# A change to a kernel

A Trainium2 kernel in raw Bass. Each change is traced through the code before it is run; then its result is given, and at the end why.

## The inputs

From the reference program:

~~~python
kernel_name = 'mk_flamingo_gated_d4_seqx_r8_3b4ec9'
~~~

The reference program's inputs, by name, type and shape:

~~~text
x: float32 [4, 512, 128]
ctx_1024: float32 [4, 77, 128]
mask_Bx1xSxS2_ff0: float32 [4, 1, 512, 77]
mask_1x1xSxS2_ik1: int32 [1, 1, 512, 77]
mask_Bx1x1xS2_fk0: float32 [4, 1, 1, 77]
g_xattn: float32 [4]
g_ffn: float32 [4]
L0_xattn_Wq: float32 [128, 128]
L0_xattn_bq: float32 [128]
L0_xattn_Wk: float32 [128, 128]
L0_xattn_bk: float32 [128]
L0_xattn_Wv: float32 [128, 128]
L0_xattn_bv: float32 [128]
L0_xattn_Wo: float32 [128, 128]
L0_xattn_bo: float32 [128]
L0_ffn_w_gate: float32 [352, 128]
L0_ffn_w_up: float32 [352, 128]
L0_ffn_w_down: float32 [128, 352]
L1_xattn_wo_w: float32 [128, 128]
L1_xattn_wo_b: float32 [128]
L1_ffn_router_w: float32 [8, 128]
L1_ffn_router_b: float32 [8]
L1_ffn_w1: float32 [8, 128, 512]
L1_ffn_b1: float32 [8, 512]
L1_ffn_w2: float32 [8, 512, 128]
L1_ffn_b2: float32 [8, 128]
L1_ffn_gamma: float32 [128]
L1_ffn_beta: float32 [128]
L2_xattn_Wq: float32 [8, 8]
L2_xattn_Wk: float32 [8, 8]
L2_xattn_Wv: float32 [8, 8]
L2_xattn_Wo: float32 [128, 128]
L2_xattn_bo: float32 [128]
L2_ffn_weight: float32 [128, 128]
L2_ffn_bias: float32 [128]
L3_xattn_WQ: float32 [128, 128]
L3_xattn_WK: float32 [128, 128]
L3_xattn_WV: float32 [128, 128]
L3_xattn_WO: float32 [128, 128]
L3_ffn_router_w: float32 [16, 128]
L3_ffn_bias: float32 [16]
L3_ffn_gate_w: float32 [16, 128, 128]
L3_ffn_up_w: float32 [16, 128, 128]
L3_ffn_down_w: float32 [16, 128, 128]
L3_ffn_sh_gate_w: float32 [128, 256]
L3_ffn_sh_up_w: float32 [128, 256]
L3_ffn_sh_down_w: float32 [256, 128]
~~~

## The kernel

This version passes the check below. Parts that the changes do not touch are left out, as marked.

~~~python
from contextlib import ExitStack
import numpy as np
import concourse.bass as bass
from concourse import mybir
F32 = mybir.dt.float32
F32R = mybir.dt.float32r
BF16 = mybir.dt.bfloat16
I32 = mybir.dt.int32
ALU = mybir.AluOpType
ACT = mybir.ActivationFunctionType
AX_X = mybir.AxisListType.X
B, S, D = 4, 512, 128
# ... lines 13 to 15 left out
TPB = S // P
T = B * TPB
# ... lines 18 to 33 left out
PAIRS = [(0, 0), (0, 1), (1, 1), (1, 2)]
ORDER = [(2 * f + i, j) for f in range(2) for i, j in ((0, 0), (0, 1), (1, 0), (1, 1), (0, 2), (1, 2))]
QUADS = [((0, 0, 0), (0, 1, 1), (1, 0, 0), (1, 1, 1)), ((0, 0, 1), (0, 1, 2), (1, 0, 1), (1, 1, 2))]
PTR = 8
def pos_of(g, j): return ORDER.index((g, j))
HEADS = (1, 2, 3)
def units_of(l, k, c):
    if l in HEADS and k == -1:
        return [(1, u) for u in (range(2) if c == 6 else range(3 * c - 22, min(3 * c - 19, 10)) if c >= 8 else ())]
    if k == -1 and c > 5:
        return [(1, u) for u in (range(2) if c == 6 else range(2 * c - 14, 2 * c - 12) if c > 7 else ())]
    first = 10 if k == 0 else 0
    return [(k + 1, u) for u in range(first + 3 * c, min(first + 3 * c + 3, 4 * TPB))] if 0 <= k + 1 < B else []
def quads_with(q): return 4 * (q // NCH) + 2 * (q % NCH // 6) + (1 if q % NCH % 6 in (0, 2) else 2)
KS = 98
SHARED = [NE, NE + 1]
STEPS = [(b, e) for b in (0, 1) for e in SHARED] + [(b, e) for b in (0, 1) for e in range(NE)] \
    + [(b, e) for b in (2, 3) for e in SHARED + list(range(NE))]
# ... lines 52 to 65 stand in the diff
def up_bank(n): return 2 + (n + 2) % 3
def sum_bank(b): return 5 + b % 2
EPS = 1e-5
EXP_BITS = 0x7F800000
RSQRT_GUESS = float(0x5F3759DF)
SCALE = [8.0 ** -0.5, 1.0, 128.0 ** -0.5, 8.0 ** -0.5]
R_BV, R_BO0, R_BO1, R_B2, R_GAM, R_BET, R_BO2, R_FB2 = range(8)
def program(nc, a, out):
    with ExitStack() as ctx:
        def sb(name, shape, dt=F32):
            return ctx.enter_context(nc.sbuf_tensor(name, shape, dt))
        def sem(name):
            return ctx.enter_context(nc.semaphore(name))
        ps = ctx.enter_context(nc.psum_tensor("ps", [P, 8, 512], F32))
        x = sb("x", [P, T, D])
        xn = sb("xn", [P, T, D])
        xnT = sb("xnT", [P, B, S])
        ident = sb("ident", [P, P])
# ... lines 84 to 109 left out
        st = sb("st", [P, T, 6])
        mv = sb("mv", [P, T, 2])
        var = sb("var", [P, T])
        nhv = sb("nhv", [P, T])
        nt = sb("nt", [P, T])
        rs = sb("rs", [P, T])
        rd = sb("rd", [P, T])
        nsh = sb("nsh", [P, T])
# ... lines 118 to 140 left out
        sco = sb("sco", [P, T, NE])
        sel = sb("sel", [P, T, NE])
        cmb = sb("cmb", [P, T, NE])
        gsc = sb("gsc", [P, T, NG, 6])
        gs = sb("gs", [P, T, NG])
        grk = sb("grk", [P, T, NG])
# ... lines 147 to 214 left out
        stats_ready, xn_ready, rstd_ready, xT_ps, xT_ready = [sem(n) for n in (
            "stats_ready", "xn_ready", "rstd_ready", "xT_ps", "xT_ready")]
        q_ps, q_hi, q_lo = sem("q_ps"), sem("q_hi"), sem("q_lo")
# ... lines 218 to 222 left out
        xq_done, xqT_ps, xqT_ready, gu_ps, silu_done, h_done, hq_done, hqT_ps, hqT_ready, f0_ps, \
            f0_done = [sem(n) for n in (
                "xq_done", "xqT_ps", "xqT_ready", "gu_ps", "silu_done", "h_done", "hq_done",
# ... lines 226 to 244 left out
        LN_ORDER = [(n, b) for n in range(4) for b in range(B)] \
# ... lines 246 to 248 left out
        SHIFTED = [(n, b) for n in (1, 2) for b in range(B)] + LN_ORDER[4 * B:6 * B] + [(7, b) for b in range(B)]
        BY_POOL = [m for m in LN_ORDER if m not in OWN]
        def shift_count(m): return [k for k in SHIFTED if (k in OWN) == (m in OWN)].index(m) + 1
# ... lines 252 to 260 left out
            def link(ins):
                n[0] += 1
                ins.then_inc(chain, 1)
                eng.wait_ge(chain, n[0])
            return link
        T_LN = [0, 2, 3, 4, 6, 7]
        def nT(t, b): return 4 * T_LN.index(t) + b
# ... lines 268 to 274 left out
        def values_out(eng, l):
# ... lines 276 to 279 left out
            for h, k0, k1, j, r0 in RUNS:
                m, c = PAIRS.index((h // 2, j)), h % 2 * DH
# ... lines 282 to 298 left out
        def _(sp):
# ... lines 300 to 401 left out
                    if k == 1 and l + 1 < L:
                        values_out(sp, l + 1)
                    if k >= 0 and l * B + k + 3 < N:
                        values_in(l * B + k + 3)
                    if l == 3 and k == 0:
                        sp.dma_start(dwS[:, :, :], a["moe_down"]).then_inc(ld_down, 16)
            def weights_in(b, e):
                k = b * NE + e
                if e == 0:
                    sp.wait_ge(cT_ready, b + 1)
                    sp.dma_start(c_parts[b].rearrange("e (t p) -> t e p", p=P), cT[:, b % 2, :]).then_inc(c_out[b], 16)
                    sp.wait_ge(c_out[b], 16)
                if k >= CRING:
                    sp.wait_ge(sc_done, k - CRING + 1)
                else:
                    sp.wait_ge(st_ps, NCH * N)
                sp.dma_start(cb[:, k % CRING, :], c_parts[b, e].partition_broadcast(P)).then_inc(cb_in[k % CRING], 16)
# ... lines 419 to 425 stand in the diff
        @block.gpsimd
        def _(pool):
            link = linker(pool, pool_chain)
            pool.memset(wst[:, 0:2, 2, :], 0.0).then_inc(const_set, 1)
            pool.memset(m1s[:, :], 0.0).then_inc(const_set, 1)
            pool.memset(PT[:, :, :], 0.0).then_inc(const_set, 1)
            pool.wait_ge(const_set, 3)
            pool.memset(QG[96:P, 2, :, :].bitcast(F32), 1.0).then_inc(const_set, 1)
            pool.wait_ge(const_set, 4)
            def key_rows(n):
                l, b = n // B, n % B
                pool.wait_ge(k_lo, l + 1)
                if n >= 2:
                    pool.wait_ge(k_out[n % 2], 32 * (n // 2))
                for dst, src in ((kmH, kcH), (kmL, kcL)):
                    last = pool.tensor_tensor(
                        dst[:, n % 2, :].rearrange("p (h k) -> p h k", k=K),
# ... lines 443 to 469 left out
            def mask_rows(n):
                pool.wait_ge(st_ps, NCH * (n - 2))
                pool.wait_ge(rstd_ready, ln_count[0])
# ... lines 473 to 483 left out
            def split_down(j):
                if j == 0:
                    pool.wait_ge(ld_down, 16)
                    pool.wait_ge(km_ready, N)
                s = slice(6 * j, 6 * j + 6)
                pool.tensor_copy(dwH[:, s, :], dwS[:, s, :]).then_inc(dw_hi, 1)
                pool.wait_ge(dw_hi, j + 1)
                pool.tensor_tensor(dwL[:, s, :], dwS[:, s, :], dwH[:, s, :].bitcast(F32), ALU.subtract).then_inc(dw_lo, 1)
            ln_count, shifts = [0], [0]
            def refine(m, nb=1):
                b = m[1]
                s = slice(b * TPB, (b + nb) * TPB)
                v, t, y = nhv[:, s], nt[:, s], rs[:, s]
                ln_count[0] += nb
                pool.wait_ge(stats_ready, LN_ORDER.index(m) + nb)
                for step in range(3):
                    link(pool.tensor_tensor(t, v, y, ALU.mult))
                    link(pool.tensor_tensor(t, t, y, ALU.mult))
                    link(pool.tensor_scalar(t, t, 1.5, None, ALU.add))
                    ins = pool.tensor_tensor(y, y, t, ALU.mult)
# ... lines 504 to 509 stand in the diff
                shifts[0] += 1
                pool.wait_ge(rstd_ready, BY_POOL.index(m) + 1)
                link(pool.tensor_tensor(nsh[:, s], mv[:, s, 0], rs[:, s], ALU.mult))
                pool.tensor_scalar(nsh[:, s], nsh[:, s], -1.0, None, ALU.mult).then_inc(nsh_ready, 1)
            def work_of(j):
                v, nb = job_of(j)
                w = [qw[:, i, 0:nb * 16].rearrange("p (b e) -> p b e", e=16) for i in range(2)]
                s = [qs2[:, j % 2, i, 0:nb].unsqueeze(2).to_broadcast([P, nb, 16]) for i in range(2)]
                return v, w, s
            def quantise_begun(j):
                v, w, s = work_of(j)
                pool.wait_ge(z_scales, j + 1)
                if j >= 1:
                    wait_job(pool, j - 1)
                pool.tensor_tensor(w[0], v, s[1], ALU.mult).then_inc(z_scaled, 1)
            def quantise_ended(j):
                v, w, s = work_of(j)
# ... lines 527 to 549 left out
            for l in range(L):
                for k in range(-2, B + 1):
# ... lines 552 to 565 left out
                    if l == 0 and k in (2, 3):
                        quantise_begun(k + 1)
                        quantise_ended(k + 1)
                    if l == 0 and k == B:
                        multiply(0)
                    if l == 2 and k == -1:
                        refine((5, 2))
                        shift((5, 2))
                    if l >= 1 and k == -1:
                        refine((2 * l + (l > 1), B - 1))
                        shift((2 * l + (l > 1), B - 1))
                    if l == 0 and k in (-1, 1, 3):
                        mask_parts((k + 1) // 2)
                    if l == 1 and k in (-1, 0, 2):
                        mask_parts((3, 4, 0, 5)[k + 1])
                    if l == 1 and k == 1:
                        last_masks()
                    if l == 2 and k == 0:
# ... lines 584 to 590 stand in the diff
                    if l == 3 and 1 <= k <= 3:
                        split_down(k - 1)
                if l == 0:
                    for j in range(1, T // 2):
                        multiply(j)
                    refine((2, 2))
                    shift((2, 2))
                if l == 1:
                    for m in LN_ORDER[4 * B:6 * B]:
                        if m not in OWN and m not in ((5, 2), (5, B - 1)):
                            refine(m)
                            shift(m)
                if l == 2:
                    for b in (1, 2):
                        refine((7, b))
                        shift((7, b))
                if l == 3:
                    for n, (b, e) in enumerate(STEPS):
                        if e < NE:
                            k = b * NE + e
# ... lines 611 to 616 stand in the diff
            act.dma_start(cst[:, :], a["cst"]).then_inc(ld_const, 16)
            act.dma_start(ident[:, :], a["ident"]).then_inc(ld_ident, 16)
            def kv_out(l):
                act.wait_ge(kv_ps, 2 * l + 1)
                act.activation(kcH[:, l, :], ps[:, 4 + l % 2, 0:B * K], ACT.Identity,
                               bias=bk[:, l:l + 1]).then_inc(k_hi, 1)
                act.wait_ge(kv_ps, 2 * l + 2)
                dst = vs[:, l * B:(l + 1) * B, :]
                act.activation(dst, ps[0:K, 6 + l % 2, :].rearrange("p (b d) -> p b d", b=B), ACT.Identity).then_inc(v_evac, 1)
            act.wait_ge(ld_const, 16)
            act.activation(tg[:, :], gates, ACT.Tanh).then_inc(tg_ready, 1)
            kv_out(0)
            act.dma_start(rows[:, :, :], a["rows"].partition_broadcast(P)).then_inc(ld_rows, 16)
            act.dma_start(v_parts[0], a["vn"].unsqueeze(1).to_broadcast([P, B, NV * VC])).then_inc(v_fill[0], 16)
            kv_out(1)
            def xT_out(t, b):
                act.wait_ge(xT_ps, nT(t, b) + 1)
                act.activation(xnT[:, b, :], ps[:, 6, :], ACT.Identity).then_inc(xT_ready, 1)
            def normalise_out(m):
                act.wait_ge(shift_of(m), shift_count(m))
                for i in range(m[1] * TPB, (m[1] + 1) * TPB):
                    ins = act.activation(xn[:, i, :], x[:, i, :], ACT.Identity, bias=nsh[:, i:i + 1], scale=rs[:, i:i + 1])
                ins.then_inc(xn_ready, 1)
# ... lines 640 to 647 left out
            def ffn_input_out(b, bank):
                act.wait_ge(xT_ps, nT(7, b) + 1)
                act.activation(xnT[:, b, :], ps[:, bank, :], ACT.Copy).then_inc(xT_ready, 1)
            def input_high(b):
                act.wait_ge(xT_ready, nT(7, b) + 1)
# ... lines 653 to 659 left out
            def attention(l):
                def xT_one(b):
                    act.wait_ge(xT_ps, nT(2 * l, b) + 1)
                    act.activation(xnT[:, b, :], ps[:, q_bank(l, b), :], ACT.Copy).then_inc(xT_ready, 1)
                def q_one(b):
                    n = l * B + b
                    act.wait_ge(q_ps, n + 1)
                    if n >= 2:
                        act.wait_ge(q_out[n % 2], 32 * (n // 2))
                    act.activation(hiT[:, n % 2, :], ps[:, q_bank(l, b), :], ACT.Identity, bias=bq[:, l:l + 1]).then_inc(q_hi, 1)
# ... lines 670 to 691 left out
                if l >= 1:
                    (ffn0, ffn1, ffn2)[l - 1](xT_one, q_one)
                if l not in HEADS:
                    xT_one(0)
                    q_one(0)
# ... lines 697 to 699 left out
                    xT_one(1)
                    q_one(1)
# ... lines 702 to 705 left out
                for k in range(-1, last + 1):
                    for c in range(NCH):
                        if c == 0 and 0 <= k and k + 2 < B:
                            xT_one(k + 2)
                        if c == 2 and 0 <= k and k + 2 < B:
                            q_one(k + 2)
# ... lines 712 to 717 left out
                        if c == 8 and k == -1 and l == 2:
                            normalise_out((5, 2))
                        if c == 8 and k == 0 and l >= 1:
                            normalise_out((2 * l + (l > 1), 3))
                        if c == 3 and k == B - 1 and l == 0:
                            ffn_weights_out()
                        if c == (6 if k == B else 3) and k >= 2 and l == 0:
                            normalise_out((1, k - 2))
                        if c == 7 and k == B - 1 and l == 0:
                            xqT_out(0)
                        if k == B and l == 0 and c in (2, 6):
                            silu(c // 3)
                            silu(c // 3 + 1)
                        if k == B and l == 0 and c == 6:
                            steps(0)
# ... lines 733 to 738 left out
                        if l == 3 and k in (2, 3):
# ... lines 740 to 742 left out
                            if c == (11, 9)[k - 2]:
                                router_out(slice((k - 2) * TPB, (k - 1) * TPB), 2)
# ... lines 745 to 750 left out
            def xqT_out(b):
                act.wait_ge(xqT_ps, b + 1)
                act.activation(xnT[:, b, :], ps[:, xq_bank(b), :], ACT.Copy).then_inc(xqT_ready, 1)
            def silu(i):
                act.wait_ge(gu_ps, i + 1)
                if i >= 2:
                    act.wait_ge(h_done, i // 2)
                act.activation(fsg[:, i % 2, :], ps[:, i % 2, 0:FI], ACT.Silu).then_inc(silu_done, 1)
            def steps(j):
                w = qh[:, j % 2, 1, :]
                act.wait_ge(h_bits, j + 1)
                act.activation(w, w, ACT.Relu, bias=magic[:, 0:1], scale=1.5 * 2.0 ** 22).then_inc(h_steps, 1)
                act.wait_ge(h_steps, 2 * j + 1)
                act.activation(w, w, ACT.Identity, bias=magic[:, 1:2]).then_inc(h_steps, 1)
            def ffn0(xT_one, q_one):
                def hT_out(i):
                    act.wait_ge(hqT_ps, i + 1)
# ... lines 768 to 792 stand in the diff
                    m = (4, b)
                    act.wait_ge(shift_of(m), shift_count(m))
                    for i in range(b * TPB, (b + 1) * TPB):
                        ins = act.activation(xn[:, i, :], xn[:, i, :], ACT.Identity, bias=nsh[:, i:i + 1], scale=rs[:, i:i + 1])
                    ins.then_inc(inner_ready, 1)
                xT_out(3, 0)
                for b in range(B):
                    for c in range(4):
                        n = 4 * b + c
                        act.wait_ge(h1_ps, n + 1)
                        if b >= 1 and c == 0:
                            act.wait_ge(f1_ps, b)
                        act.activation(h1[:, c, :], ps[:, h1_bank(c), :], ACT.Relu, bias=b1[:, c:c + 1]).then_inc(h1_ready, 1)
                        if b == 3 and c == 1:
                            inner_out(1)
                    if b + 1 < B:
                        xT_out(3, b + 1)
                    if b == 1:
                        inner_out(0)
                    if b == 2:
                        normalise_out((5, 0))
                        xT_one(0)
                        q_one(0)
                inner_out(2)
                normalise_out((5, 1))
                xT_one(1)
                q_one(1)
                inner_out(3)
            def ffn2(xT_one, q_one):
                act.wait_ge(w8T_ps, 1)
                act.activation(w8T[:, :], ps[:, 5, 0:64].bitcast(BF16), ACT.Copy).then_inc(w8T_ready, 1)
                for b in range(B):
                    if b >= 2:
                        xT_one(b - 2)
                    if b == 2:
                        q_one(0)
# ... lines 829 to 832 left out
                    if b == 3:
                        q_one(1)
                    if b >= 1:
                        normalise_out((7, b - 1))
            def ffn3():
# ... lines 838 to 847 left out
                def result_out(b):
                    act.wait_ge(f3_step, STEPS.index((b, NE - 1)) + 1)
# ... lines 850 to 853 left out
                for n in range(NS):
# ... lines 855 to 858 left out
                    if n in WEIGHTS_AT:
                        weights_out(WEIGHTS_AT[n])
                    if n >= 1:
                        hidden_high(n - 1)
                    if n == LATE_OUT:
                        attT_out(N - 1)
                    if n in INPUT_AT:
                        ffn_input_out(INPUT_AT[n], 7)
                        input_high(INPUT_AT[n])
                    if n == ROUTER_AT:
                        router_out(slice(2 * TPB, 4 * TPB), 7)
                    if n in RESULT_AT:
                        result_out(RESULT_AT[n])
# ... lines 872 to 877 left out
        def _(dve):
# ... lines 879 to 940 left out
            def statistics(src, b):
                tiles = range(b * TPB, (b + 1) * TPB)
                s = slice(b * TPB, (b + 1) * TPB)
# ... lines 944 to 949 left out
                dve.tensor_scalar(nhv[:, s], mv[:, s, 1], EPS, -0.5, ALU.add, ALU.mult)
                link(dve.tensor_scalar(var[:, s], mv[:, s, 1], EPS, None, ALU.add))
                dve.tensor_scalar(rs[:, s].bitcast(I32), var[:, s].bitcast(I32), -0.5, RSQRT_GUESS,
                                  ALU.mult, ALU.add).then_inc(stats_ready, 1)
            def refine_own(m):
                b = m[1]
                v, t, y = [w[:, b * TPB:(b + 1) * TPB] for w in (nhv, nt, rs)]
                dve.wait_ge(stats_ready, LN_ORDER.index(m) + 1)
                for step in range(3):
# ... lines 959 to 961 left out
                if m in SHIFTED:
                    s = slice(b * TPB, (b + 1) * TPB)
                    link(dve.tensor_tensor(nsh[:, s], mv[:, s, 0], rs[:, s], ALU.mult))
                    dve.tensor_scalar(nsh[:, s], nsh[:, s], -1.0, None, ALU.mult).then_inc(own_shift, 1)
            def apply(src, n, b):
                if (n, b) not in OWN:
                    dve.wait_ge(rstd_ready, BY_POOL.index((n, b)) + 1)
                for i in range(b * TPB, (b + 1) * TPB):
                    ins = dve.tensor_scalar(xn[:, i, :], src[:, i, :], mv[:, i, 0:1], rs[:, i:i + 1], ALU.subtract, ALU.mult)
# ... lines 971 to 1013 left out
            def route(b, part):
                ts = slice(b * TPB, (b + 1) * TPB)
# ... lines 1016 to 1072 left out
            def statistics_piece(src, b, p):
                tiles = range(b * TPB, (b + 1) * TPB)
                s = slice(b * TPB, (b + 1) * TPB)
# ... lines 1076 to 1084 left out
                if p == 3:
                    dve.tensor_scalar(nhv[:, s], mv[:, s, 1], EPS, -0.5, ALU.add, ALU.mult)
                    link(dve.tensor_scalar(var[:, s], mv[:, s, 1], EPS, None, ALU.add))
                    dve.tensor_scalar(rs[:, s].bitcast(I32), var[:, s].bitcast(I32), -0.5, RSQRT_GUESS,
                                      ALU.mult, ALU.add).then_inc(stats_ready, 1)
# ... lines 1090 to 1098 left out
            def piece_of_inner_sum(b, p):
                s = slice(b * TPB, (b + 1) * TPB)
# ... lines 1101 to 1109 left out
            def piece_of_ffn1(b, p):
                s = slice(b * TPB, (b + 1) * TPB)
# ... lines 1112 to 1160 left out
            def residual(b):
                xs = x[:, b * TPB:(b + 1) * TPB, :]
                dve.wait_ge(f0_ps, b + 1)
                dve.scalar_tensor_tensor(out=xs, in0=ps[:, 6 + b % 2, :].rearrange("p (t d) -> p t d", d=D),
                                         scalar=tg[:, 4:5], in1=xs, op0=ALU.mult, op1=ALU.add).then_inc(f0_done, 1)
                dve.wait_ge(f0_done, b + 1)
                next_input(1, b)
                refine_own((2, b))
            def attention(l):
# ... lines 1170 to 1192 left out
                def residual(b):
                    n = l * B + b
                    xs = x[:, b * TPB:(b + 1) * TPB, :]
                    gate = tg[:, l:l + 1]
                    dve.wait_ge(y_done, n + 1)
                    if l == 1:
                        link(dve.tensor_scalar(yb[:, :, :], yb[:, :, :], 0.0, None, ALU.max))
                    link(dve.scalar_tensor_tensor(out=xs, in0=yb[:, :, :], scalar=gate, in1=xs, op0=ALU.mult, op1=ALU.add))
                    next_input(2 * l, b)
                def after(k, c):
# ... lines 1203 to 1208 left out
                    if k == 3 and l == 3:
                        if c == 0:
                            scores_out(slice(0, TPB))
# ... lines 1212 to 1263 left out
                for k in range(-1, B + (l < 3)):
                    for c in range(NCH):
# ... lines 1266 to 1272 left out
                                last_of_ffn2(u)
                        if c == 3 and 0 <= k and k + 2 < B:
                            q_rest(k + 2)
                        if c == 3 and k >= 1:
                            normalise(l * B + k - 1, 1)
                        if c == 7 and k >= 1 and l < 3:
                            residual_read(k - 1)
                            residual(k - 1)
                        if c == 7 and k >= 1 and l == 3:
                            last_residual(k - 1)
                        after(k, c)
                    if 0 <= k < B:
                        normalise(l * B + k, 0)
                    if k == B and l in (1, 2):
                        normalise_batch(2 * l + 1, B - 1)
                        if l == 2:
                            amax(B - 1)
# ... lines 1290 to 1306 stand in the diff
                    maximum(0, u // G, u % G)
                    piece_of_ffn0(2, u)
            def ffn1(q_rest, maximum):
                def inner_sum(b):
                    s = slice(b * TPB, (b + 1) * TPB)
                    y = ps[:, 4 + b % 2, :].rearrange("p (t d) -> p t d", d=D)
                    dve.wait_ge(f1_ps, b + 1)
                    dve.tensor_tensor(yb[:, :, :], y, rows[:, R_B2, :].unsqueeze(1).to_broadcast([P, TPB, D]), ALU.add).then_inc(f1_read, 1)
                    dve.wait_ge(f1_read, b + 1)
                    link(dve.tensor_tensor(xn[:, s, :], xn[:, s, :], yb[:, :, :], ALU.add))
                    statistics(xn, b)
                    if (4, b) in OWN:
                        refine_own((4, b))
                def residual(b):
                    s = slice(b * TPB, (b + 1) * TPB)
                    dve.wait_ge(inner_ready, b + 1)
                    g = rows[:, R_GAM, :].unsqueeze(1).to_broadcast([P, TPB, D])
                    be = rows[:, R_BET, :].unsqueeze(1).to_broadcast([P, TPB, D])
                    link(dve.tensor_tensor(xn[:, s, :], xn[:, s, :], g, ALU.mult))
                    link(dve.tensor_tensor(xn[:, s, :], xn[:, s, :], be, ALU.add))
                    link(dve.scalar_tensor_tensor(out=x[:, s, :], in0=xn[:, s, :], scalar=tg[:, 5:6], in1=x[:, s, :], op0=ALU.mult, op1=ALU.add))
                    next_input(3, b)
                    if (5, b) in OWN:
                        refine_own((5, b))
                inner_sum(0)
                residual(0)
# ... lines 1333 to 1335 left out
                residual(1)
# ... lines 1337 to 1344 left out
            def ffn2(q_rest, maximum):
# ... lines 1346 to 1350 left out
                def residual(b):
                    xs = x[:, b * TPB:(b + 1) * TPB, :]
                    y = ps[:, 6 + b % 2, :].rearrange("p (t d) -> p t d", d=D)
                    fb = rows[:, R_FB2, :].unsqueeze(1).to_broadcast([P, TPB, D])
                    dve.wait_ge(f2_ps, b + 1)
                    dve.scalar_tensor_tensor(out=y8[:, :, :], in0=y, scalar=am[:, 6:7], in1=fb, op0=ALU.mult, op1=ALU.add).then_inc(f2_read, 1)
                    dve.wait_ge(f2_read, b + 1)
                    link(dve.scalar_tensor_tensor(out=xs, in0=y8[:, :, :], scalar=tg[:, 6:7], in1=xs, op0=ALU.mult, op1=ALU.add))
                    next_input(5, b)
                    if (7, b) in OWN:
                        refine_own((7, b))
# ... lines 1362 to 1369 left out
                residual(0)
                quantised(2)
                residual(1)
                q_rest(0)
                quantised(3)
                residual(2)
# ... lines 1376 to 1379 left out
            def ffn3():
                def residual(b):
                    xs = x[:, b * TPB:(b + 1) * TPB, :]
                    dve.wait_ge(yT3_ps, b + 1)
                    dve.scalar_tensor_tensor(out=xs, in0=ps[:, 7, :].rearrange("p (t d) -> p t d", d=D),
                                             scalar=tg[:, 7:8], in1=xs, op0=ALU.mult, op1=ALU.add).then_inc(x_final, 1)
# ... lines 1386 to 1390 left out
                for n, (b, e) in enumerate(STEPS):
# ... lines 1392 to 1397 left out
                    if n == LATE_IN:
                        normalise(N - 1, 1)
                    if n == LATE_Y:
                        last_residual(B - 1)
                    if n == 1:
                        scores_out(slice(TPB, 2 * TPB))
# ... lines 1404 to 1407 left out
                    if n == LATE_X:
                        normalise_batch(7, 3)
                    if n - 1 in INPUT_AT:
                        input_low(INPUT_AT[n - 1])
                    if n == ROUTER_AT + 1:
                        scores_out(slice(2 * TPB, 4 * TPB))
                    if n in ROUTE_AT:
                        route(*ROUTE_AT[n])
                    if n in RESIDUAL_AT:
                        residual(RESIDUAL_AT[n])
                hidden_low(NS - 1)
                residual(B - 1)
# ... lines 1420 to 1433 left out
        def _(pe):
# ... lines 1435 to 1449 left out
            def xn_transposed(t, b):
                pe.wait_ge(y_done, B * (t // 2 + 1))
                pe.wait_ge(xn_ready, 4 * t + b + 1)
                if b >= 1:
                    pe.wait_ge(xT_ready, nT(t, b))
# ... lines 1455 to 1462 left out
            def router(b, bank):
                pe.wait_ge(xT_ready, nT(7, b) + 1)
# ... lines 1465 to 1498 left out
            def attention(l):
                def turn_input(b):
                    n = l * B + b
                    pe.wait_ge(xn_ready, 4 * (2 * l) + b + 1)
                    if b == 1:
                        pe.wait_ge(q_lo, n)
                    elif b >= 2:
                        pe.wait_ge(mT_ready, n - 1)
                    for k in range(TPB):
                        ins = pe.transpose(ps[:, q_bank(l, b), k * P:(k + 1) * P], xn[:, b * TPB + k, :], ident[:, :])
                    ins.then_inc(xT_ps, 1)
                def queries(b):
                    pe.wait_ge(xT_ready, nT(2 * l, b) + 1)
                    pe.matmul(ps[:, q_bank(l, b), :], wq_of(l), xnT[:, b, :], start=True, stop=True).then_inc(q_ps, 1)
                def scores(b, i, g):
                    n = l * B + b
                    u = n * 4 * TPB + i * G + g
                    q = slice(i * P, (i + 1) * P)
# ... lines 1517 to 1557 left out
                def turned_scores(b, c):
# ... lines 1559 to 1565 left out
                    o, r = ps[0:w, 4 + q % 2, :], slice(r0, r0 + w)
# ... lines 1567 to 1574 left out
                def weighted_sums(b, f, s):
# ... lines 1576 to 1581 left out
                    for i, t, j in QUADS[s]:
                        g, p0 = 2 * f + i, 32 * (2 * i + t)
                        q = n * NCH + pos_of(g, j)
                        pe.matmul(ps[p0:p0 + VC, 6 + f, :], VN[:, n % 3, g * 4 + PAIRS.index((t, j)), :], PT[:, q % PTR, :],
                                  start=s == 0, stop=s == 1, skip_group_check=True).then_inc(pv_done, 1)
                if l >= 1:
                    (ffn0, ffn1, ffn2)[l - 1](turn_input, queries, scores)
                if l not in HEADS:
                    turn_input(0)
                    queries(0)
# ... lines 1592 to 1594 left out
                    turn_input(1)
                    queries(1)
# ... lines 1597 to 1603 left out
                for k in range(-1, B + (l < 3)):
# ... lines 1605 to 1610 left out
                    for c in range(NCH):
                        if c == 0 and 0 <= k and k + 2 < B:
                            turn_input(k + 2)
# ... lines 1614 to 1617 left out
                        if c == 2 and 0 <= k and k + 2 < B:
                            queries(k + 2)
# ... lines 1620 to 1636 left out
                        if c == 5 and k == B and l == 0:
                            up(2)
                        if c == 6 and k >= 1:
                            project(l * B + k - 1)
                        if c == 7 and k == B and l == 0:
                            up(3)
                        if c == 6 and k == B - 1 and l == 0:
                            input_transposed(0)
                        if c in (8, 10) and k == B - 1 and l == 0:
                            up(c // 2 - 4)
# ... lines 1647 to 1659 left out
            def input_transposed(b):
# ... lines 1661 to 1663 left out
                else:
                    pe.wait_ge(xqT_ready, b)
# ... lines 1666 to 1668 left out
            def up(i):
                b, q = i // TPB, slice(i % TPB * P, (i % TPB + 1) * P)
                pe.wait_ge(xqT_ready, b + 1)
                if i == 1:
                    pe.wait_ge(y_done, B - 1)
                if i >= 2:
                    pe.wait_ge(h_done, i // 2)
                pe.matmul(ps[:, i % 2, 0:FI], xnT[:, b, q], wqt[:, 0, :], start=True, stop=True)
                pe.matmul(ps[:, 2 + i % 2, 0:FI], xnT[:, b, q], wqt[:, 1, :], start=True, stop=True).then_inc(gu_ps, 1)
            def ffn0(turn_input, queries, scores):
                def turn(i):
                    pe.wait_ge(hq_done, i // 2 + 1)
                    if i == 0:
                        pe.wait_ge(y_done, B)
                    if i >= 1:
                        pe.wait_ge(hqT_ready, i)
                    for c, (f0, fw) in enumerate(FQ):
                        ins = pe.transpose(ps[0:fw, 4, c * P:(c + 1) * P], fh[:, i // 2 % 3, i % 2, f0:f0 + fw], ident[:, :])
                    ins.then_inc(hqT_ps, 1)
                def down(i):
                    b = i // TPB
                    pe.wait_ge(hqT_ready, i + 1)
                    if i % TPB == 0 and b >= 2:
                        pe.wait_ge(f0_done, b - 1)
                    for c, (f0, fw) in enumerate(FQ):
                        ins = pe.matmul(ps[:, 6 + b % 2, i % TPB * D:(i % TPB + 1) * D], hqT[0:fw, i % 2, c, :], wdT[0:fw, c, :],
                                        start=c == 0, stop=c == 2)
# ... lines 1696 to 1726 stand in the diff
            def ffn1(turn_input, queries, scores):
                pe.wait_ge(ld_ffn1, 48)
                def second(b):
                    pe.wait_ge(h1_ready, 4 * (b + 1))
                    if b >= 2:
                        pe.wait_ge(f1_read, b - 1)
                    for i in range(TPB):
                        for c in range(4):
                            ins = pe.matmul(ps[:, 4 + b % 2, i * D:(i + 1) * D], h1[:, c, i * P:(i + 1) * P], w2s[:, c, :],
                                            start=c == 0, stop=c == 3)
                    ins.then_inc(f1_ps, 1)
                xn_transposed(3, 0)
                for b in range(B):
                    pe.wait_ge(xT_ready, nT(3, b) + 1)
                    for c in range(4):
                        if 4 * b + c >= 2:
                            pe.wait_ge(h1_ready, 4 * b + c - 1)
# ... lines 1744 to 1747 left out
                    if b == 2:
                        turn_input(0)
                        queries(0)
                for u in range(4 * TPB):
                    scores(0, u // G, u % G)
                    fill(1)
                    if u == 6:
                        turn_input(1)
                    if u == 8:
                        queries(1)
            def ffn2(turn_input, queries, scores):
# ... lines 1759 to 1763 left out
                for b in range(B):
                    if b >= 2:
                        turn_input(b - 2)
                    if b == 2:
                        queries(0)
# ... lines 1769 to 1774 left out
                    if b == 3:
                        queries(1)
# ... lines 1777 to 1785 left out
            def ffn3():
# ... lines 1787 to 1808 left out
                def down(n, b, e):
                    pe.wait_ge(h_hi, n + 1)
                    pe.wait_ge(h_lo, n + 1)
                    if n == 0:
                        pe.wait_ge(dw_lo, 3)
                        pe.wait_ge(exp_done, NCH * N)
                    if (b, e) == (1, NE):
                        pe.wait_ge(cT_ready, 1)
                    if b >= 2 and e == NE:
                        pe.wait_ge(y3_ready, b - 1)
                    o, r = ps[:, sum_bank(b), :], n % 3
                    pe.matmul(o, dwH[:, e, :], hH[:, r, :], start=e == NE, stop=False)
                    pe.matmul(o, dwL[:, e, :], hH[:, r, :], start=False, stop=False)
                    pe.matmul(o, dwH[:, e, :], hL[:, r, :], start=False, stop=e == NE - 1).then_inc(f3_step, 1)
                def turn_result(b):
                    pe.wait_ge(y3_ready, b + 1)
                    if b == 0:
                        pe.wait_ge(cT_ready, 2)
                    if b == 1:
                        pe.wait_ge(cT_ready, 3)
                    if b == 2:
                        pe.wait_ge(cT_ready, 4)
                    if b == 3:
                        pe.wait_ge(x_final, 3)
                    for i in range(TPB):
                        ins = pe.transpose(ps[:, 7, i * D:(i + 1) * D], y_sb[:, b % 2, i * P:(i + 1) * P], ident[:, :])
                    ins.then_inc(yT3_ps, 1)
                for n in range(NS + DLAG):
                    if n < NS:
                        gate_up(n, *STEPS[n])
                    if n == LATE_IN:
                        turn_sums(N - 1, 1)
                    if n == LATE_OUT:
                        att_transposed(N - 1)
                    if n == LATE_Y:
                        project(N - 1)
                    if n in INPUT_AT:
                        if INPUT_AT[n] == 2:
                            pe.wait_ge(y_done, N)
                        else:
# ... lines 1849 to 1854 stand in the diff
                        if WEIGHTS_AT[n] == 1:
                            pe.wait_ge(rt_sig, 4)
                        if WEIGHTS_AT[n] == 2:
                            pe.wait_ge(x_final, 1)
                        if WEIGHTS_AT[n] == 3:
                            pe.wait_ge(x_final, 2)
# ... lines 1861 to 1868 stand in the diff
            ffn3()
def kernel(**inputs):
    import concourse.bacc as bacc
    from concourse.bass_utils import run_bass_kernel_spmd as run
    return launch(inputs, bacc, run)
def layout(i):
    f = np.float32
    i = {k: np.asarray(v) for k, v in i.items()}
    col = lambda v: v.reshape(-1, P).T
    zero = np.zeros(D, f)
    r = np.arange(P)
    owner = np.arange(GK) // K
    turned = np.arange(GK) % K
    kinit = np.zeros((32, G, GK), f)
    kinit[2:10] = -(np.arange(8)[:, None] % HG == owner).astype(f)[:, None, :]
    vn = np.zeros((P, NV, VC), f)
    for h, k0, k1, j, r0 in RUNS:
        for g in range(G):
            vn[r0:r0 + k1 - k0, g * 4 + PAIRS.index((h // 2, j)), 2 * DH + h % 2] = 1
    a = dict(
        x=i["x"],
        ident=np.eye(P, dtype=f),
        ctxT=i["ctx_1024"].reshape(B * K, D).T,
        wp=np.stack([i["L0_xattn_Wq"], i["L0_xattn_Wk"], i["L0_xattn_Wv"], i["L0_xattn_Wo"],
                     i["L1_xattn_wo_w"].T, i["L2_xattn_Wo"].T,
# ... lines 1894 to 1898 left out
        cst=np.concatenate([(r[:, None] // DH == np.arange(H)).astype(f), (r[:, None] % 32 // DH == np.arange(HG)).astype(f),
# ... lines 1900 to 1902 left out
                            np.stack([np.tile(i["L2_xattn_" + n].T, (H, 1)) for n in ("Wq", "Wk", "Wv")], 1).reshape(P, 3 * DH),
                            np.tile(np.concatenate([i["g_xattn"], i["g_ffn"]]), (P, 1)),
                            i["L3_ffn_router_w"].T, np.tile(i["L3_ffn_bias"], (P, 1))], 1),
# ... lines 1906 to 1910 left out
        m2T=i["mask_1x1xSxS2_ik1"].reshape(S, K).T,
# ... lines 1912 to 1934 left out
~~~

## The check

Each version is built for the chip and then run in the instruction-level simulator with its race detector on. The run must end, and the outputs must be finite and agree with the reference within bounds. A version can fail by a data race, a semaphore race, a deadlock, NaN or inf, wrong values, a read of memory that it has not written, or a refusal by the build. The simulator fills memory that was never written with NaN and refuses most reads of bytes that still belong to an earlier tile.

## Change 1, to the kernel above

~~~diff
--- before.py
+++ after.py
@@ -52,14 +52,16 @@
 NS = len(STEPS)
 ROUTE_PARTS = 11
 CRING = 4
-WEIGHTS_AT = {0: 0, 15: 1, 31: 2, 50: 3}
+WEIGHTS_AT = {0: 0, 15: 1, 32: 2, 50: 3}
 RESULT_AT = {24: 0, 40: 1, 58: 2}
-RESIDUAL_AT = {26: 0, 42: 1, 60: 2}
+TURN_AT = {25: 0, 41: 1, 59: 2}
+RESIDUAL_AT = {27: 0, 43: 1, 61: 2}
 ROUTE_AT = {1 + p: (1, p) for p in range(ROUTE_PARTS)} | {15 + p + p // 2: (2, p) for p in range(ROUTE_PARTS)} \
     | {31 + p + p // 2: (3, p) for p in range(ROUTE_PARTS)}
-LATE_IN, LATE_OUT, LATE_Y, LATE_X = 0, 2, 3, 6
-INPUT_AT = {7: 2, 9: 3}
-ROUTER_AT = 12
+LATE_IN, LATE_OUT, LATE_Y, LATE_X = 0, 2, 3, 8
+INPUT_AT = {7: 2, 11: 3}
+ROUTER_AT = 13
+ROOT_AT = {4: 0, 5: 1, 6: 2}
 DLAG = 3
 def q_bank(l, b): return 5 if l == 1 and b < 2 else 2
 def h1_bank(c): return 3 + c % 2 * 4
@@ -419,7 +421,7 @@
             for b in range(B):
                 for e in range(NE):
                     weights_in(b, e)
-                    if b >= 1 and e == 8:
+                    if b >= 1 and e == 13:
                         store(b - 1)
             store(B - 1)
             sp.wait_ge(stored, 16 * B)
@@ -504,6 +506,19 @@
                     if step < 2:
                         link(ins)
                 ins.then_inc(rstd_ready, nb)
+            def refine_third(m, step):
+                s = slice(m[1] * TPB, (m[1] + 1) * TPB)
+                v, t, y = nhv[:, s], nt[:, s], rs[:, s]
+                if step == 0:
+                    pool.wait_ge(stats_ready, LN_ORDER.index(m) + 1)
+                link(pool.tensor_tensor(t, v, y, ALU.mult))
+                link(pool.tensor_tensor(t, t, y, ALU.mult))
+                link(pool.tensor_scalar(t, t, 1.5, None, ALU.add))
+                ins = pool.tensor_tensor(y, y, t, ALU.mult)
+                if step < 2:
+                    link(ins)
+                else:
+                    ins.then_inc(rstd_ready, 1)
             def shift(m):
                 b = m[1]
                 s = slice(b * TPB, (b + 1) * TPB)
@@ -584,7 +599,7 @@
                         split_experts(gH, gL, 0)
                     if l == 2 and k == 1:
                         split_experts(uH, uL, 1)
-                    if k >= 1:
+                    if k >= 1 and (l < 3 or k < B):
                         refine((2 * l + (l > 1) + 1, k - 1))
                         if l == 0:
                             shift((1, k - 1))
@@ -611,6 +626,8 @@
                             pool.wait_ge(s3_done, n + 1)
                             pool.wait_ge(cb_in[k % CRING], 16 * (k // CRING + 1))
                             pool.tensor_tensor(sg[:, n % 3, :], sg[:, n % 3, :], cb[:, k % CRING, :], ALU.mult).then_inc(sc_done, 1)
+                        if n in ROOT_AT:
+                            refine_third((8, B - 1), ROOT_AT[n])
         @block.scalar
         def _(act):
             link = linker(act, act_chain)
@@ -768,25 +785,29 @@
                     act.activation(hqT[:, i % 2, 0:2, :], ps[:, 4, 0:256].rearrange("p (c q) -> p c q", q=P), ACT.Copy)
                     act.activation(hqT[0:96, i % 2, 2, :], ps[0:96, 4, 256:384], ACT.Copy).then_inc(hqT_ready, 1)
                 xqT_out(1)
-                for j in range(2, T // 2 + 2):
+                for j in range(2, T // 2):
+                    if j == 5:
+                        normalise_out((2, 0))
+                    for h in range(2):
+                        silu(2 * j + h)
+                        if j >= 3:
+                            hT_out(2 * j - 6 + h)
+                    if j == 7:
+                        normalise_out((2, 1))
+                    if j in (5, 7):
+                        xT_one(j // 2 - 2)
+                    steps(j - 1)
+                    if j in (5, 7):
+                        q_one(j // 2 - 2)
                     if j in (3, 5):
                         xqT_out((j + 1) // 2)
-                    if j in (5, 7):
-                        normalise_out((2, j // 2 - 2))
-                    if j < T // 2:
-                        silu(2 * j)
-                        silu(2 * j + 1)
-                    if j <= T // 2:
-                        steps(j - 1)
                     if j == 3:
                         normalise_out((1, B - 1))
-                    if j in (5, 7):
-                        xT_one(j // 2 - 2)
-                    if j >= 2:
-                        hT_out(2 * j - 4)
-                        if j in (5, 7):
-                            q_one(j // 2 - 2)
-                        hT_out(2 * j - 3)
+                hT_out(T - 6)
+                hT_out(T - 5)
+                steps(T // 2 - 1)
+                for i in range(T - 4, T):
+                    hT_out(i)
                 normalise_out((2, 2))
             def ffn1(xT_one, q_one):
                 def inner_out(b):
@@ -1290,17 +1311,16 @@
             def ffn0(q_rest, maximum):
                 for j in range(1, T // 2):
                     product(j)
+                    if j in (4, 6):
+                        residual(j // 2 - 2)
                     if j == 1:
                         quantise_batch(2)
                     if j == 4:
                         quantise_batch(3)
                     scaled(j)
                     rounded(j - 1)
-                    if j == 3:
-                        residual(0)
                     if j == 5:
                         q_rest(0)
-                        residual(1)
                 q_rest(1)
                 rounded(T // 2 - 1)
                 for u in range(4 * TPB):
@@ -1696,31 +1716,37 @@
                     if i % TPB == TPB - 1:
                         ins.then_inc(f0_ps, 1)
                 input_transposed(1)
-                for j in range(2, T // 2 + 1):
+                for j in range(2, T // 2):
+                    for h in range(2):
+                        up(2 * j + h)
+                        if j >= 3:
+                            turn(2 * j - 6 + h)
+                    if j in (5, 7):
+                        turn_input(j // 2 - 2)
+                    if j >= 3:
+                        down(2 * j - 6)
+                        down(2 * j - 5)
+                    if j in (5, 7):
+                        queries(j // 2 - 2)
                     if j in (3, 5):
                         input_transposed((j + 1) // 2)
-                    if j < T // 2:
-                        up(2 * j)
-                        up(2 * j + 1)
-                    if j in (5, 7):
-                        turn_input(j // 2 - 2)
-                    if j <= T // 2:
-                        turn(2 * j - 4)
-                        if j >= 3:
-                            down(2 * j - 5)
-                        if j in (5, 7):
-                            queries(j // 2 - 2)
-                        turn(2 * j - 3)
-                        down(2 * j - 4)
+                turn(T - 6)
+                turn(T - 5)
+                down(T - 6)
+                down(T - 5)
                 pe.wait_ge(silu_done, T)
                 for u in range(4 * TPB):
                     scores(0, u // G, u % G)
+                    if u == 1:
+                        turn(T - 4)
+                        turn(T - 3)
+                        down(T - 4)
                     if u == 2:
+                        down(T - 3)
+                    if u == 4:
                         turn(T - 2)
-                    if u == 4:
-                        down(T - 3)
+                    if u == 6:
                         turn(T - 1)
-                    if u == 6:
                         down(T - 2)
                     if u == 8:
                         down(T - 1)
@@ -1849,6 +1875,7 @@
                             pe.wait_ge(xT_ready, nT(7, 2) + 1)
                         ffn_input(INPUT_AT[n], 7)
                     if n == ROUTER_AT:
+                        pe.wait_ge(xT_ready, nT(7, 3) + 1)
                         router(2, 7)
                         router(3, 7)
                     if n in WEIGHTS_AT:
@@ -1861,8 +1888,8 @@
                         turn_weights(WEIGHTS_AT[n])
                     if n >= DLAG:
                         down(n - DLAG, *STEPS[n - DLAG])
-                    if n in RESULT_AT:
-                        turn_result(RESULT_AT[n])
+                    if n in TURN_AT:
+                        turn_result(TURN_AT[n])
                 turn_result(B - 1)
             for l in range(L):
                 attention(l)
~~~

### Trace

1. Hunks in order.
- Constants: `WEIGHTS_AT` batch 2 moves 31→32; new `TURN_AT` (25, 41, 59); `RESIDUAL_AT` +1; `LATE_X` 6→8; `INPUT_AT` batch 3 9→11; `ROUTER_AT` 12→13; new `ROOT_AT`. Touches bank 7, `xT_ready`, `cT_ready`, `x_final`, `yT3_ps`.
- SP: `store(b - 1)` moves from e == 8 to e == 13.
- Pool: new `refine_third` on `nhv`, `nt`, `rs`; `stats_ready`, `rstd_ready`.
- Pool: refine (8, 3) leaves the attention loop (l == 3, k == B).
- Pool: its three steps run at n = 4, 5, 6 of the STEPS loop.
- ACT `ffn0` reordered: banks 0, 1, 4, 5; `hqT` slots; `xnT`.
- DVE `ffn0`: `residual(0)` to j = 4, `residual(1)` to j = 6.
- PE `ffn0` reordered: `turn`, `down` lag one j more.
- PE: new wait on `xT_ready` before the router in bank 7.
- PE: `turn_result` at `TURN_AT`.

2. `hqT` has two slots, `i % 2`. `hT_out(i)` writes slot i%2 and the printed wait is only `act.wait_ge(hqT_ps, i + 1)`; `down(i)` reads slot i%2. Is `down(i-2)` finished before `hT_out(i)` writes? It needs `down(i-2)` issued before `turn(i)` on PE, whose last transpose raises `hqT_ps`. The Trainium skill, "TensorE: Matmul & The Clock Gate", states that matmuls start and end in program order, and a transpose is a matmul. New PE order: j=3: turn 0, turn 1, down 0, down 1; j=4: turn 2, turn 3, down 2, down 3; j=7: turn 8, 9, down 8, 9; then turn 10, 11, down 10, 11; u=1: turn 12, 13, down 12; u=2: down 13; u=4: turn 14; u=6: turn 15, down 14; u=8: down 15. Each `down(i-2)` precedes `turn(i)`. Closed.

3. Bank 4: `turn(i)` waits `hqT_ready >= i`, raised by the second copy of `hT_out(i-1)`. ACT issues hT_out 0..9 in the loop, then 10, 11, `steps(7)`, 12..15: ascending, so counts match indices. The reuse is ordered.

4. Cycle test across PE, ACT, DVE, Pool for `ffn0`. `up(2j+h)` needs `h_done >= j`, that is product(j-1) on DVE. `silu(2j+h)` needs that `up`. `turn(2j-6+h)` needs `hq_done >= j-2`, from multiply(j-3), which follows rounded(j-3); DVE issues that in its trip j-2, after ACT's `steps(j-3)` from ACT trip j-2. PE trip j: up(2j), turn(2j-6), up(2j+1), turn(2j-5) needing hT_out(2j-6); ACT trip j: silu(2j), hT_out(2j-6), silu(2j+1), hT_out(2j-5). The two orders interleave without a loop.

5. `residual(0)` at DVE j=4, after product(4): needs `f0_ps >= 1` from `down(3)` at PE j=4, which needs hT_out(3) in ACT j=4, behind silu(8), silu(9), needing product(3) only. ACT j=5 opens with `normalise_out((2, 0))`, waiting on the shift from `refine_own((2, 0))` inside `residual(0)`. DVE reaches it after product(4) and the earlier rounded(2), needing `steps(2)` at ACT j=3. No cycle. `residual(1)` at DVE j=6 needs `down(7)` at PE j=6, hT_out(7) at ACT j=6, reachable after product(5). `normalise_out((2, 1))` sits at ACT j=7 after silu(14), silu(15), hT_out(8), hT_out(9); product(7) follows `residual(1)`, no loop back.

6. `q_rest(0)` at DVE j=5 needs `q_one(0)` at ACT j=5, after `steps(4)` (needs scaled(4), DVE j=4) and `queries(0)`, after `down(4)`, `down(5)`, needing hT_out(4), (5), earlier in ACT j=5. `turn_input(1)` at PE j=7 waits `q_lo >= 4+1`, from `q_rest(0)`. `q_rest(1)` needs `q_one(1)` behind `steps(6)`, needing scaled(6). Tail: turn 12 needs `hq_done >= 7`: rounded(6) in DVE j=7, after `steps(6)`. Turn 14 needs rounded(7), after `steps(7)`, which ACT issues after hT_out(11) and before hT_out(12). All satisfiable. `down(8)` waits `f0_done >= 1`, `down(12)` waits `f0_done >= 2`: banks 6 and 7 guarded.

7. `xn_ready` counts: ACT order becomes (1,3) at the end of j=3, then (2,0), (2,1), (2,2), the same sequence as before. `input_transposed(3)` now sits at the end of PE j=5, ahead of `up(12)`; `xqT_out(3)` at the end of ACT j=5, ahead of silu(12). `xT_one(0)` overwrites `xnT[:, 0]`, read by up(0..3), issued long before `turn_input(0)`; `xT_one(1)` likewise after up(4..7). Which bank `xq_bank` names and the waits of `input_transposed` are left out. `input_transposed(3)` now follows `queries(0)` in bank `q_bank(1, 0) = 5`; the printed lines show no clash.

8. `fh` slot `i // 2 % 3`: the turns of pair j-3 now run in PE trip j, while product(j) would reuse the same slot if it writes `fh`. product(j) needs silu(2j+1), after up(2j+1), which follows turn(2j-6) but precedes turn(2j-5). So the read of `fh[:, (j-3)%3, 1]` by turn(2j-5) is not ordered before product(j) through `silu_done`. Whether product(j) writes `fh`, and whether it waits on `hqT_ps`, stands in lines left out. Under the old order both turns of pair j-3 ran in trip j-1, before up(2j), so the `gu_ps`→`silu_done` chain alone covered them. With three slots and a lag of three, any writer of pair j gated by `silu_done` alone overlaps turn(2j-5). `multiply(j)` comes later, through rounded(j) and `steps(j)` at ACT j+1, behind hT_out(2j-5), so it is safe. The product is the exposed writer; its body is not printed.

9. `refine_third((8, 3))`: statistics come from `last_residual(3)` at DVE n=3, after `project(N-1)` at PE n=3. Pool waits at n=4. `ln_count` is not raised, and only `mask_rows` reads it, earlier. Steps 0 and 1 are linked; step 2 raises `rstd_ready`, awaited by `normalise_batch(7, 3)` at n=8. Does Pool block before? STEPS[0..3] are shared; at n=4, k=0, it waits `s3_done >= 5` and `cb_in`, which needs `cT_ready >= 1` from n=0. n=6 needs `s3_done >= 7`; DVE passes n=6, 7 before n=8. No cycle.

10. Bank 7: `ffn_input(2)` n=7, `ffn_input(3)` n=11 waits `xT_ready >= nT(7,2)+1`; the router at 13 now waits `nT(7,3)+1`. `scores_out` at 14; `turn_weights(1)` at 15 waits `rt_sig >= 4`. `turn_result(0)` at 25 waits `cT_ready >= 2`; residual at 27; `turn_weights(2)` at 32 waits `x_final >= 1`. Batch 1: turn 41, residual 43, weights 50 wait `x_final >= 2`. Batch 2: turn 59 waits `cT_ready >= 4`. Route 2 ends at 15+10+5 = 30, route 3 at 46. Batch 2 experts start at n=38 if NE = 16 (last step of batch 0 at 19+DLAG precedes 24), after 32.

11. SP: `store(0)` follows `weights_in(1, 13)`, n = 33, needing `sc_done` up to k=25, n=29; `x_final >= 1` comes at 27. `weights_in(2, 0)` follows. `store(1)` after k=45, residual at 43. No stall loop.

12. Weighing. No deadlock appears in the printed order, and bank 7, bank 4 and `hqT` close on printed waits. The riskiest access is turn(2j-5) reading `fh` slot (j-3)%3 against product(j), whose lines are left out, so the printed code does not establish a race. The `hqT` reuse closes by PE order and `hqT_ps`; the router closes by the new `xT_ready` wait. A pass is forecast with modest confidence, a data race being the next likeliest.

Verdict before the run: it passes the check (chance of passing: 55 in 100).

### Result

The version failed with a data race.

~~~text
PsumBankConflict: PSUM bank conflict (core 0): Activation READ(ps) and the earlier PE WRITE(ps) both use PSUM bank 5, partitions 0-31, and nothing orders them: the earlier instruction is PE instruction #400 and engine Activation is only synchronized with PE instructions through #396.
Prior Instruction I-6796 :  PE Matmult out=[dt.float32@ps_set+2944:[[4096, 128], [1, 128]]] in=[dt.float32@ident_set:[[128, 128], [1, 128]], dt.float32@xn_set+1920:[[2048, 128], [1, 128]]] start_tensor_calc=True stop_tensor_calc=True is_transpose=True tile_size=(128, 128) tile_position=(0, 0)  update:S[xqT_ps]++1
Current Instruction I-2210 : ACT Activation wait:S[q_out0]>=64 out=[dt.float32r@hiT_set:[[1024, 128], [1, 512]]] in=[dt.float32@ps_set+2560:[[4096, 128], [1, 512]], dt.float32@cst_set+22:[[97, 128], [1, 1]], 1, 0] func=ActivationFunctionType.Identity  update:S[q_hi]++1
~~~

## Trying a fix

The prior PE write, PE #400, is a transpose of `xn` tile 15 (1920 / 128) to offset 2944 = 2560 + 384, raising `xqT_ps`: the last one of `input_transposed(3)`, in bank 5. The ACT read is `q_one(0)` for l = 1, n = 4, in `q_bank(1, 0) = 5`. `q_one` waits for `queries(0)`, which fits #396. The change put `input_transposed(3)` after `queries(0)` in trip j = 5, so it overwrites queries not yet read; step 7 saw this order but dismissed it. In this fix PE transposes before `turn_input(0)`. ACT here also runs `xqT_out(3)` before `normalise_out((2, 0))`, because `turn_input(0)` waits only for `xn_ready >= 9`. The end of trip 4 on both engines supplies both orders and keeps the new interleaving.

~~~diff
--- before.py
+++ after.py
@@ -800,6 +800,6 @@
                     if j in (5, 7):
                         q_one(j // 2 - 2)
-                    if j in (3, 5):
-                        xqT_out((j + 1) // 2)
+                    if j in (3, 4):
+                        xqT_out(j - 1)
                     if j == 3:
                         normalise_out((1, B - 1))
@@ -1729,6 +1729,6 @@
                     if j in (5, 7):
                         queries(j // 2 - 2)
-                    if j in (3, 5):
-                        input_transposed((j + 1) // 2)
+                    if j in (3, 4):
+                        input_transposed(j - 1)
                 turn(T - 6)
                 turn(T - 5)
~~~

ACT finishes reading bank 5 in `xqT_out(3)` before it raises `xn_ready` to 9, so `turn_input(0)` and `queries(0)` follow safely and nothing overwrites them before `q_one(0)`. Batch 3 was normalised at ACT j = 3, and `up(12)` still comes later, so no cycle appears. The counts stay in ascending order. The left-out body of `product`, with its possible `fh` reuse from step 8, and the later bank 7 moves may still hide a second fault. Chance of passing: 66 in 100.

The patched version passed the check.

The pass confirms the order of bank 5: `xqT_out(3)` now reads it before `normalise_out((2, 0))` raises `xn_ready` to 9, and `queries(0)` comes later. The patch cures the fault, though no chip ran it. It gives up only the late place of `input_transposed(3)` and `xqT_out(3)`; the head of trip 5 on both engines, as before the change, gives the same order. The pass does not show what orders `fh` in the lines left out.

## Why change 1 failed

The Trainium skill, "PSUM — Partial Sum Buffer", gives the rule: accesses of two engines to one bank and quadrant need a semaphore between them. Before the change, `input_transposed(3)` and `xqT_out(3)` opened trip 5, ahead of `normalise_out((2, 0))`, and the wait of `turn_input(0)` covered both. The printed `pe.wait_ge(xqT_ready, b)` was already met by `xqT_out(2)` and held nothing back.

A chip could be harmed, depending on timing: wrong queries if the transposes land before the read, or a collision error if the accesses overlap (not run).

The trace in hindsight. Step 7 reached the spot and let it go with "the printed lines show no clash". It noted that `xq_bank` is left out and then treated `xq_bank(3)` as another bank. Elimination points to 5: `up` holds banks 0 to 3, `turn` bank 4, `down` banks 6 and 7.

Step 7 also called the waits of `input_transposed` left out. One is printed, `pe.wait_ge(xqT_ready, b)`; it suggests a bank reused from batch to batch, and it says nothing of `q_one(0)`. Step 12 then listed banks 7 and 4 as closed and never weighed bank 5.

Step 1 is also too broad where it says that `down` lags one j more. The even-numbered calls do, but `down(2 * j - 5)` stays in trip j for j = 3 to 7. This had no part in the fault.

Step 8's suspicion on `fh` was not the reported fault. The patched version keeps the same order of `up` and `turn` and passed, which settles nothing about the chip. The counts in steps 2 to 6 and 9 to 11 hold on recount.

To carry over. When a change reorders PE work, list the users of each PSUM bank in the new order and find, for every write, the wait that follows the last read of the previous contents. If a bank function is not visible, infer it from the banks left free and treat a moved write as sharing until shown otherwise.
